# A change to a kernel

A Trainium2 kernel in raw Bass. Each change is traced through the code before it is run; then its result is given, and at the end why.

## The inputs

From the reference program:

~~~python
kernel_name = 'mk_hybrid_d1_jaxref_r8_ab92a6'
~~~

The reference program's inputs, by name, type and shape:

~~~text
L0_attn_a_x: float32 [8, 512, 128]
L0_attn_a_norm_w: float32 [128]
L0_attn_a_in_proj_W: float32 [128, 772]
L0_attn_a_conv_W: float32 [4, 512]
L0_attn_a_conv_b: float32 [512]
L0_attn_a_dt_bias: float32 [4]
L0_attn_a_A_log: float32 [4]
L0_attn_a_D: float32 [4]
L0_attn_a_gnorm_w: float32 [256]
L0_attn_a_zero_W: float32 [128, 256]
L0_attn_a_one_W: float32 [128, 256]
L0_attn_a_fusion_W: float32 [768, 128]
L0_attn_b_Wqkv_w: float32 [384, 128]
L0_attn_b_Wqkv_b: float32 [384]
L0_attn_b_out_w: float32 [128, 128]
L0_attn_b_out_b: float32 [128]
L0_attn_b_distance_decay: float32 [1]
L0_ffn_wqkv: float32 [2, 128, 1536]
L0_ffn_q_scale: float32 [2, 64]
L0_ffn_k_scale: float32 [2, 64]
L0_ffn_wo: float32 [2, 512, 128]
L0_ffn_ln_g: float32 [2, 128]
L0_ffn_ln_b: float32 [2, 128]
L0_ffn_w1: float32 [2, 128, 682]
L0_ffn_b1: float32 [2, 682]
L0_ffn_w2: float32 [2, 341, 128]
L0_ffn_b2: float32 [2, 128]
~~~

## The kernel

This version passes the check below. Parts that the changes do not touch are left out, as marked.

~~~python
import numpy as np
import concourse.bass as bass
from concourse import mybir
F32 = mybir.dt.float32
BF16 = mybir.dt.bfloat16
ALU = mybir.AluOpType
ACT = mybir.ActivationFunctionType
AX = mybir.AxisListType
P = 128
B, L = 8, 512
TPS = L // P
NT = B * TPS
# ... lines 13 to 22 left out
DEPTH = 2
H, DH = 8, 64
INNER = H * DH
WIN = 64
PAIRS = H // 2
SLOTS = TPS
# ... lines 29 to 36 left out
def shape_constants():
    half = np.arange(0, DH, 2, dtype=np.float32)
# ... lines 39 to 44 left out
    scale = base[None, :] ** power[:, None]
    scale = np.concatenate([scale, scale], -1).astype(np.float32)
# ... lines 47 to 65 left out
    def take(self, *shape, dtype=F32):
        n = int(np.prod(shape))
        words = n if dtype == F32 else (n + 1) // 2
        ap = self.tensor[:, self.at:self.at + words]
        if dtype != F32:
            ap = ap.bitcast(dtype)
        self.at += (words + 7) // 8 * 8
        self.high = max(self.high, self.at)
        if len(shape) == 1:
            return ap
        names = " ".join(f"d{i}" for i in range(len(shape)))
        sizes = {f"d{i}": s for i, s in enumerate(shape[:-1])}
        return ap.rearrange(f"p ({names}) -> p {names}", **sizes)
class Steps:
    def __init__(self, eng, sem, per_round, hold=None):
        self.hold = hold
        self.eng, self.sem, self.per_round, self.base, self.n = eng, sem, per_round, 0, 0
# ... lines 83 to 92 left out
def bc(ap, axis, n):
    ap = ap.unsqueeze(axis)
    shape = list(ap.shape)
    shape[axis] = n
    return ap.to_broadcast(shape)
def hybrid_block(nc, a, out):
    from contextlib import ExitStack
    ctx = ExitStack()
    with ctx:
        def sem(name):
            return ctx.enter_context(nc.semaphore(name))
        ctx.enter_context(nc.allow_non_contiguous_dma(reason="small parameters, one per partition"))
        store = ctx.enter_context(nc.sbuf_tensor("store", [P, 52000], F32))
        mem = Arena(store)
        bank = [ctx.enter_context(nc.psum_tensor(f"bank{i}", [P, 512], F32)) for i in range(8)]
# ... lines 108 to 110 left out
        ident, tri_le, tri_gt = tri[:, 0, :], tri[:, 1, :], tri[:, 2, :]
# ... lines 112 to 115 left out
        minus_half = mem.take(64)
        stat_all, mv_all, rstd_all = mem.take(NT, 6), mem.take(NT, 2), mem.take(NT)
        wqkv = mem.take(3 * INNER)
        wo = mem.take(PAIRS, P)
        qk_scale = mem.take(2, DH)
# ... lines 121 to 133 left out
        sq = mem.take(2, INNER)
        straight = mem.take(4, INNER)
        turned = mem.take(4, INNER)
        roped = mem.take(2, INNER)
        rope = mem.take(TPS, 2, 2, DH)
        norm = mem.take(4, H)
        qT = mem.take(PAIRS, P)
        kT = mem.take(PAIRS, WIN + L)
        V = mem.take(SLOTS, INNER)
        VA = mem.take(SLOTS, INNER)
# ... lines 144 to 154 stand in the diff
        frstd = mem.take(2, TPS)
        fn = mem.take(TPS, P)
        fnT = mem.take(2, L)
        gate = mem.take(3, L)
        hidden = mem.take(2, 3, L)
        high = mem.at
        mem.at = mark
# ... lines 162 to 168 left out
        mem.at = max(mem.at, values_end)
# ... lines 170 to 178 left out
        mem.at = mark
# ... lines 180 to 187 left out
        mem.at = max(mem.at, values_end)
# ... lines 189 to 215 left out
        mem.at = max(high, mem.at)
# ... lines 217 to 222 left out
        ff_w = sem("ff_w")
        met = sem("met")
        held = sem("held")
        ln_stat, ln_mv, ln_eps, ln_rstd, ln_ready = sem("ln_stat"), sem("ln_mv"), sem("ln_eps"), sem("ln_rstd"), sem("ln_ready")
# ... lines 227 to 242 stand in the diff
        fvar_done, frstd_done, fn_ready = sem("fvar_done"), sem("frstd_done"), sem("fn_ready")
        fnT_done, fnT_ready, up_done = sem("fnT_done"), sem("fnT_ready"), sem("up_done")
        gate_ready, hidden_ready, down_done, down_added = (
            sem("gate_ready"), sem("hidden_ready"), sem("down_done"), sem("down_added"))
# ... lines 247 to 274 left out
        LN_START, LN_STEPS = 2 - (B - 1), B - 1
        NORM, NORM_A = (1, 3), 2
        ATTN_LOADS, FF_LOADS = 4, 10
        SEQS = B * DEPTH
# ... lines 279 to 284 left out
        def hold(eng):
            eng.sem_inc(held, 1)
# ... lines 287 to 291 left out
        def start_pool(pool):
# ... lines 293 to 299 left out
            nc.gpsimd.tensor_copy(causal_b[:, :, :], bc(tri[:, 3, :], 1, NH)).then_inc(init_done, 1)
# ... lines 301 to 331 left out
        def prepare_decay_act(act):
            act.wait_ge(dd_step, 2)
            nc.scalar.activation(dist, dist, ACT.Exp, scale=rate[:, 2:3]).then_inc(dd_step, 1)
            act.wait_ge(dd_step, 3)
            nc.scalar.activation(decay[:, :], dist, ACT.Copy, scale=float(1.0 / np.sqrt(np.float32(DA))))
        def prepare_dve(dve):
            dve.wait_ge(prep_w, 16 * PREP_LOADS)
            nc.vector.tensor_scalar(rate[:, 1:2], rate[:, 0:1], -1.0, None, ALU.mult).then_inc(dd_step, 1)
# ... lines 340 to 348 left out
        def load_attn(sp, l):
            sp.dma_start(wqkv, a["L0_ffn_wqkv"][bass.ds(l, 1), :, :].rearrange("o p n -> (o p) n")).then_inc(attn_w, 16)
            sp.dma_start(wo, a["L0_ffn_wo"][bass.ds(l, 1), :, :].rearrange("o (b p) n -> p (o b) n", p=P)).then_inc(attn_w, 16)
            for i, name in enumerate(("q_scale", "k_scale")):
                sp.dma_start(qk_scale[:, i, :], a[f"L0_ffn_{name}"][bass.ds(l, 1), :].to_broadcast([P, DH])).then_inc(attn_w, 16)
        def load_ff(sp, l):
# ... lines 355 to 361 left out
            for half in range(2):
                at = half * HID
                sp.dma_start(b1[:, half, 0:2], a["L0_ffn_b1"][bass.ds(l, 1), at:at + 2 * P].rearrange("o (b p) -> p (o b)", p=P)).then_inc(ff_w, 16)
                sp.dma_start(b1[0:n, half, 2:3], a["L0_ffn_b1"][bass.ds(l, 1), at + 2 * P:at + HID].rearrange("o p -> p o")).then_inc(ff_w, 16)
# ... lines 366 to 382 left out
        def first_x(pe, q):
            for j in range(TPS):
                pe.wait_ge(y_in[j], (48 if j else 32) * (q + 1))
                nc.tensor.transpose(bank[1][:, j * P:(j + 1) * P], yq[:, j, :], ident).then_inc(xT_done, 1)
        def first_qk(pe, q, j):
# ... lines 388 to 390 left out
            for i in range(2):
                pe.wait_ge(rot_done, 8 * q + 2 * j + i + 1)
                nc.tensor.matmul(bank[i][:, :], hT[:, j * P:(j + 1) * P], wqkv[:, i * INNER:(i + 1) * INNER],
                                 start=True, stop=True).then_inc(qk_done, 1)
        def first_v(pe, q, j):
            pe.wait_ge(v_ready, 4 * q + j + 1)
            nc.tensor.matmul(bank[2][:, :], hT[:, j * P:(j + 1) * P], wqkv[:, 2 * INNER:3 * INNER],
                             start=True, stop=True).then_inc(v_done, 1)
        def first_squares(act, q, j):
            n = 4 * q + j
            for i in range(2):
                act.wait_ge(qk_done, 2 * n + i + 1)
                if i == 0:
                    act.wait_ge(ss_done, n + 1)
                nc.scalar.activation(sq[:, i, :], bank[i][:, :], ACT.Square).then_inc(sq_done, 1)
# ... lines 406 to 411 stand in the diff
                nc.vector.tensor_copy(hT[:, j * P:(j + 1) * P], bank[1][:, j * P:(j + 1) * P]).then_inc(hT_ready, 1)
        def first_rotate(dve, q, j):
            if j == 0:
                dve.wait_ge(tab_ready, 6 * (q // B + 1))
            for i in range(2):
# ... lines 417 to 419 left out
                nc.vector.tensor_tensor(straight[:, at, :].rearrange("p (h d) -> p h d", d=DH),
                                        bank[i][:, :].rearrange("p (h d) -> p h d", d=DH),
                                        bc(rope[:, j, i, 0, :], 1, H), ALU.mult)
                src = bank[i][:, :].rearrange("p (h u d) -> p h u d", u=2, d=DH // 2)[:, :, ::-1, :]
                dst = turned[:, at, :].rearrange("p (h u d) -> p h u d", u=2, d=DH // 2)
                nc.vector.tensor_tensor(dst, src, bc(rope[:, j, i, 1, :].rearrange("p (u d) -> p u d", u=2), 1, H),
                                        ALU.mult).then_inc(rot_done, 1)
            n = 4 * q + j
            flat = norm[:, 2 * j:2 * j + 2, :].rearrange("p i h -> p (i h)")
            dve.wait_ge(roped_done, 2 * n + 2)
            nc.vector.tensor_reduce(flat, sq[:, :, :].rearrange("p i (h d) -> p (i h) d", d=DH), AX.X, ALU.add).then_inc(ss_done, 1)
            dve.wait_ge(ss_done, n + 2)
            nc.vector.tensor_scalar(flat, flat, 1e-24, None, ALU.max).then_inc(clip_done, 1)
        def rope_table(i):
            half = DH // 2
            nc.gpsimd.tensor_tensor(rope[:, :, i, 0, :], rope_base[:, :, i, 0, :], bc(qk_scale[:, i, :], 1, TPS),
                                    ALU.mult).then_inc(tab_ready, 1)
            for u in range(2):
                at, frm = slice(u * half, (u + 1) * half), slice((1 - u) * half, (2 - u) * half)
                nc.gpsimd.tensor_tensor(rope[:, :, i, 1, at], rope_base[:, :, i, 1, at], bc(qk_scale[:, i, frm], 1, TPS),
                                        ALU.mult).then_inc(tab_ready, 1)
        def transformer_sp(sp, call):
            norm = NORM[call]
            def shift_values(q, j):
                n = 4 * q + j
                sp.wait_ge(v_ready, n + 2)
                sp.dma_start(VA[WIN:P, j, :], V[0:WIN, j, :]).then_inc(va_in[j], 16)
                if j < TPS - 1:
                    sp.wait_ge(o_done, n + SLOTS - 2)
                    sp.dma_start(VA[0:WIN, j + 1, :], V[WIN:P, j, :]).then_inc(va_in[j], 16)
            for l in range(DEPTH):
                q0 = l * B + call * SEQS
                for s in range(0, B - 1):
                    if l == 0:
                        sp.wait_ge(ln_ready, B * norm + s + 2)
# ... lines 455 to 483 left out
        def transformer_pe(pe, call):
            def x_transpose(q, j, first):
# ... lines 486 to 488 left out
                nc.tensor.transpose(bank[1 if first else 2][:, j * P:(j + 1) * P], yq[:, j, :], ident).then_inc(xT_done, 1)
# ... lines 490 to 501 left out
            def qk_transpose(q, j):
                for i in range(2):
                    pe.wait_ge(roped_done, 8 * q + 2 * j + i + 5)
                    for b in range(PAIRS):
                        last = nc.tensor.transpose(bank[5 + i][:, b * P:(b + 1) * P], roped[:, i, b * P:(b + 1) * P], ident)
                    last.then_inc(qkT_done, 1)
            def scores(q, j, ff_ahead=False):
                n2 = 8 * q + 2 * j
                if ff_ahead:
                    pe.wait_ge(down_added, q + 1)
                pe.wait_ge(qT_ready, n2 + 2)
                pe.wait_ge(exp_done, n2 + 2)
                hold(pe)
                for e in range(2):
                    rows = slice(e * DH, (e + 1) * DH)
                    for half in range(2):
                        first = 1 if j == 0 and half == 0 else 0
                        nc.tensor.matmul(bank[3 + e][half * WIN:(half + 1) * WIN, :], ident_b[rows, rows],
                                         band_b[rows, first, :, :].rearrange("p b w -> p (b w)"),
                                         start=True, stop=False, skip_group_check=True)
                for b in range(PAIRS):
                    for e in range(2):
                        rows = slice(e * DH, (e + 1) * DH)
                        for half in range(2):
                            last = nc.tensor.matmul(bank[3 + e][half * WIN:(half + 1) * WIN, b * P:(b + 1) * P],
                                                    qT[rows, b, half * WIN:(half + 1) * WIN],
                                                    kT[rows, b, j * P + half * WIN:(j + 1) * P + half * WIN],
                                                    start=False, stop=(b == PAIRS - 1), skip_group_check=True)
                        if b == PAIRS - 1:
# ... lines 531 to 537 stand in the diff
                    last = nc.tensor.transpose(bank[5 + e][:, b * P:(b + 1) * P], prob[:, e, b, :], ident)
                last.then_inc(pT_done, 1)
            def weigh_values(q, j):
# ... lines 541 to 560 stand in the diff
                    last = nc.tensor.matmul(bank[7][:, 0:P], oT[:, b, :], wo[:, b, :],
                                            start=(b == 0), stop=(b == PAIRS - 1))
                last.then_inc(wo_done, 1)
            def attention_sequence(q, before, more, ff_ahead=False):
                for j in range(TPS):
                    prev = (q, j - 1) if j else (q - 1, TPS - 1)
                    has_prev = before or j > 0
                    nxt = (q, j + 1) if j < 3 else (q + 1, 0)
                    ahead = (q, 3) if j == 0 else (q + 1, j - 1)
                    has_next, has_ahead = more or j < 3, more or j == 0
                    scores(q, j, ff_ahead and j == 0)
                    if has_prev:
                        weigh_values(*prev)
                    if more or j < 2:
# ... lines 575 to 587 stand in the diff
                    if more:
                        x_transpose(q + 1, j, False)
            def ff_normed(q, first=False):
                pe.wait_ge(fn_ready, q + 1)
                if first:
                    pe.wait_ge(v_ready, 4 * q + 4 * B + 1)
                for j in range(TPS):
                    last = nc.tensor.transpose(bank[2][:, j * P:(j + 1) * P], fn[:, j, :], ident)
                last.then_inc(fnT_done, 1)
            def ff_up(q, i, odd, first=False):
# ... lines 598 to 600 left out
                if first and i == 0:
                    pe.wait_ge(exp_done, 8 * (q + B) + 2)
                if first and i == 1:
                    pe.wait_ge(pT_ready, 8 * (q + B))
                pe.wait_ge(hidden_ready, 3 * q + i + 1)
                for half in (1, 0):
                    to = bank[3 + 2 * ((odd + i) % 2) + half][0:n, :]
                    nc.tensor.matmul(to, w1[:, half * HID + at:half * HID + at + n], fnT[:, odd, :],
# ... lines 609 to 626 left out
            def ff_rounds(q0, l):
                new = l < DEPTH - 1
                q1 = q0 + B
# ... lines 630 to 657 left out
                if new:
                    project_v(q1, 1, False)
                    qk_transpose(q1, 0)
                    for i in range(2):
                        project_qk(q1, 2, i)
            for l in range(DEPTH):
                q0 = l * B + call * SEQS
# ... lines 665 to 680 left out
                attention_sequence(q0, False, True, l > 0)
                for s in range(1, B - 1):
                    attention_sequence(q0 + s, True, True)
                attention_sequence(q0 + (B - 1), True, False)
                ff_normed(q0, True)
# ... lines 686 to 692 stand in the diff
                ff_rounds(q0, l)
        def transformer_act(act, call):
            def squares(q, j):
                n = 4 * q + j
                for i in range(2):
                    act.wait_ge(qk_done, 2 * n + i + 1)
                    if i == 0:
                        act.wait_ge(ss_done, n + 1)
                    nc.scalar.activation(sq[:, i, :], bank[i][:, :], ACT.Square).then_inc(sq_done, 1)
            def copy_v(q, j):
                n = 4 * q + j
                act.wait_ge(v_done, n + 1)
                act.wait_ge(o_done, n + 1)
                nc.scalar.activation(V[:, j, :], bank[2][:, :], ACT.Copy).then_inc(v_ready, 1)
            def copy_qkT(q, j):
                n2 = 8 * q + 2 * j
                act.wait_ge(qkT_done, n2 + 3)
                nc.scalar.activation(qT[:, :, :].rearrange("p b t -> p (b t)"), bank[5][:, :], ACT.Copy).then_inc(qT_ready, 1)
                act.wait_ge(qkT_done, n2 + 4)
                nc.scalar.activation(kT[:, :, WIN + j * P:WIN + (j + 1) * P], bank[6][:, :].rearrange("p (b t) -> p b t", b=PAIRS),
                                     ACT.Copy).then_inc(qT_ready, 1)
            def exps(q, j, e):
                n2 = 8 * q + 2 * j
# ... lines 716 to 731 stand in the diff
                    if more or j < 2:
# ... lines 733 to 746 stand in the diff
                act.wait_ge(up_done, 6 * q + 2 * i + 1)
                nc.scalar.activation(gate[0:n, i, :], bank[4 + 2 * ((odd + i) % 2)][0:n, :], ACT.Gelu,
                                     bias=b1[0:n, 1, i:i + 1]).then_inc(gate_ready, 1)
            def ff_affine(q, odd):
                act.wait_ge(fnT_done, q + 1)
                nc.scalar.activation(fnT[:, odd, :], bank[2][:, :], ACT.Identity, scale=ln_gb[:, 0:1],
                                     bias=ln_gb[:, 1:2]).then_inc(fnT_ready, 1)
            def ff_rounds(q0, l):
                new = l < DEPTH - 1
                q1 = q0 + B
                for s in range(B):
                    q, odd = q0 + s, s % 2
                    ff_gate(q, 0, odd)
                    if new and s == B - 1:
                        squares(q1, 0)
# ... lines 762 to 767 left out
                    ff_gate(q, 1, odd)
                    if new and s == B - 1:
                        copy_v(q1, 0)
                    ff_gate(q, 2, odd)
# ... lines 772 to 780 stand in the diff
                    copy_qkT(q0, 0)
                attention_sequence(q0, False, True)
                for s in range(1, B - 1):
                    attention_sequence(q0 + s, True, True)
                attention_sequence(q0 + (B - 1), True, False)
# ... lines 786 to 798 left out
        def norm_gather(dve, n, slot, count=TPS):
            dve.wait_ge(ln_stat, n)
            hold(dve)
# ... lines 802 to 804 left out
        def norm_rstd(pool, n, slot, count=TPS):
# ... lines 806 to 810 left out
            nc.gpsimd.tensor_tensor(r, r, minus_half[:, 0:count], ALU.pow).then_inc(ln_rstd, 1)
        def norm_apply(dve, n, s, slot, tiles=range(TPS)):
            dve.wait_ge(ln_rstd, n)
            for i in tiles:
                t, m = bass.ds(4 * s + i, 1), bass.ds(slot + i, 1)
                last = nc.vector.tensor_scalar(Y[:, t, :].rearrange("p o d -> p (o d)"), X[:, t, :].rearrange("p o d -> p (o d)"),
                                               mv_all[:, m, 0], rstd_all[:, m], ALU.subtract, ALU.mult)
            if tiles[-1] == TPS - 1:
                last.then_inc(ln_ready, 1)
        def transformer_dve(dve, call):
# ... lines 821 to 823 left out
            def rotate(q, j, i):
                n2, at = 8 * q + 2 * j, 2 * (j % 2) + i
                dve.wait_ge(sq_done, n2 + i + 1)
                dve.wait_ge(roped_done, n2 + i + 1)
                nc.vector.tensor_tensor(straight[:, at, :].rearrange("p (h d) -> p h d", d=DH),
                                        bank[i][:, :].rearrange("p (h d) -> p h d", d=DH),
                                        bc(rope[:, j, i, 0, :], 1, H), ALU.mult)
                src = bank[i][:, :].rearrange("p (h u d) -> p h u d", u=2, d=DH // 2)[:, :, ::-1, :]
                dst = turned[:, at, :].rearrange("p (h u d) -> p h u d", u=2, d=DH // 2)
                nc.vector.tensor_tensor(dst, src, bc(rope[:, j, i, 1, :].rearrange("p (u d) -> p u d", u=2), 1, H),
                                        ALU.mult).then_inc(rot_done, 1)
            def square_sums(q, j):
                n = 4 * q + j
                flat = norm[:, 2 * (j % 2):2 * (j % 2) + 2, :].rearrange("p i h -> p (i h)")
                dve.wait_ge(roped_done, 2 * n + 2)
                nc.vector.tensor_reduce(flat, sq[:, :, :].rearrange("p i (h d) -> p (i h) d", d=DH), AX.X, ALU.add).then_inc(ss_done, 1)
                dve.wait_ge(ss_done, n + 2)
                nc.vector.tensor_scalar(flat, flat, 1e-24, None, ALU.max).then_inc(clip_done, 1)
            def maxima(q, j, e):
# ... lines 843 to 858 stand in the diff
                nc.vector.tensor_tensor(y, bank[7][:, 0:P], y, ALU.add).then_inc(wo_added, 1)
            def attention_sequence(s, q, before, more, norm_more=False, ff_from=None):
                for j in range(TPS):
                    if ff_from is not None and j in (1, 2):
                        ff_stats(ff_from + j - 1, j - 1)
                    if ff_from is not None and j == 3:
                        ff_normalize(ff_from, 0, ff_from == 0)
                    has_prev = before or j > 0
                    prev = (q, j - 1) if j else (q - 1, TPS - 1)
                    if j and more:
                        take_x(q + 1, j - 1, False)
                    if j == 0 and before:
# ... lines 871 to 884 stand in the diff
                        norm_sums(dve, s + 2, FIRST)
                    if norm_more and j == 1:
                        norm_gather(dve, LN_START + LN_STEPS * NORM[call] + 2 + s, FIRST)
                    if norm_more and j > 1:
                        norm_apply(dve, LN_START + LN_STEPS * NORM[call] + 2 + s, s + 2, FIRST, range(2 * j - 4, 2 * j - 2))
            def ff_stats(q, odd):
# ... lines 891 to 893 left out
                last.then_inc(fstat_done, 1)
                dve.wait_ge(fstat_done, q + 1)
                hold(dve)
# ... lines 897 to 899 left out
            def ff_normalize(q, odd, first=False):
# ... lines 901 to 903 left out
                for j in range(TPS):
                    last = nc.vector.tensor_scalar(fn[:, j, :], fq[:, odd, j, :], fmv[:, odd, j, 0:1],
                                                   frstd[:, odd, j:j + 1], ALU.subtract, ALU.mult)
                last.then_inc(fn_ready, 1)
            def ff_product(q, i, odd):
# ... lines 909 to 911 left out
                nc.vector.scalar_tensor_tensor(out=hidden[0:n, odd, i, :], in0=bank[3 + 2 * ((odd + i) % 2)][0:n, :],
                                               scalar=b1[0:n, 0, i:i + 1], in1=gate[0:n, i, :],
                                               op0=ALU.add, op1=ALU.mult).then_inc(hidden_ready, 1)
# ... lines 915 to 924 left out
            def ff_rounds(q0, l):
                new = l < DEPTH - 1
                decayed = call == 0 and not new
                q1, n = q0 + B, LN_START + LN_STEPS * NORM_A + 1
                for s in range(B):
# ... lines 930 to 938 left out
                    if new and s == B - 1:
                        dve.wait_ge(tab_ready, 6 * (l + 1 + (call * DEPTH + 1)))
                        rotate_tile(q1, 0)
# ... lines 942 to 948 left out
                    if new and s == B - 1:
                        square_sums(q1, 0)
# ... lines 951 to 954 left out
                    if new and s == B - 2:
                        for j in range(TPS):
                            take_x(q1, j, True)
                ff_product(q0 + (B - 1), 2, 1)
                if new:
                    rotate_tile(q1, 1)
                    square_sums(q1, 1)
                ff_add(B - 1, q0 + (B - 1), bank[3], not new)
            for l in range(DEPTH):
                q0 = l * B + call * SEQS
                attention_sequence(0, q0, False, True, l == 0)
# ... lines 966 to 972 stand in the diff
                ff_rounds(q0, l)
        def transformer_pool(pool, call):
            def add_turned(q, j, i):
# ... lines 976 to 986 stand in the diff
                    pool.wait_ge(norm_done, 4 * q + j + 1)
                pool.wait_ge(add_done, n2 + i + 1)
                pool.wait_ge(qkT_done, n2 + i + 1)
                nc.gpsimd.tensor_tensor(roped[:, i, :].rearrange("p (h d) -> p h d", d=DH),
                                        straight[:, at, :].rearrange("p (h d) -> p h d", d=DH),
                                        bc(norm[:, at, :], 2, DH), ALU.mult).then_inc(roped_done, 1)
# ... lines 993 to 1003 stand in the diff
                        norm_rstd(pool, LN_START + LN_STEPS * NORM[call] + 2 + s, FIRST)
            def pre_add(s):
                i = bass.ds(4 * s, TPS)
                nc.gpsimd.tensor_tensor(X[:, i, :], X[:, i, :], Y[:, i, :], ALU.add).then_inc(pre_added, 1)
            def ff_rstd(q, odd):
                pool.wait_ge(fvar_done, q + 1)
                hold(pool)
                r = frstd[:, odd, :]
                nc.gpsimd.tensor_scalar(r, fmv[:, odd, :, 1], EPS, None, ALU.add).then_inc(feps_done, 1)
                pool.wait_ge(feps_done, q + 1)
                nc.gpsimd.tensor_tensor(r, r, minus_half[:, 0:TPS], ALU.pow).then_inc(frstd_done, 1)
            for l in range(DEPTH):
                q0 = l * B + call * SEQS
# ... lines 1017 to 1019 left out
                    pool.wait_ge(attn_w, (l + (call * DEPTH + 1)) * (16 * ATTN_LOADS))
                    rope_table(0)
                    rope_table(1)
# ... lines 1023 to 1030 stand in the diff
                    if call == 0 and last_layer and s == 3:
                        norm_rstd(pool, LN_START + LN_STEPS * NORM_A + 1, 0, FIRST)
                    if last_layer:
                        pre_add(s)
# ... lines 1035 to 1040 left out
        def transformer_zeros(pool):
            nc.gpsimd.memset(kT[:, :, 0:WIN], 0.0)
            nc.gpsimd.memset(VA[0:WIN, 0, :], 0.0).then_inc(zeros_done, 1)
        def decayed_x(pe):
            pe.wait_ge(ln_ready, B * NORM_A + 1)
            for j in range(TPS):
                last = nc.tensor.transpose(bank[1][:, j * P:(j + 1) * P], Y[:, j, :], ident)
# ... lines 1048 to 1057 left out
        def decayed_with_bias(act, t):
            act.wait_ge(aqk_done, t + 1)
            nc.scalar.activation(afull[:, t, :], bank[1][:, :], ACT.Identity, bias=bqk[:, t:t + 1])
            nc.scalar.activation(apart[:, t, 0, :], bank[1][:, :], ACT.Identity, bias=bqk[:, t:t + 1]).then_inc(afull_ready, 1)
# ... lines 1062 to 1076 left out
        def decayed_combine(sp, t, half):
# ... lines 1078 to 1080 left out
            for x in range(PARTS):
                rows = to[x * PARTS * DA:(x + 1) * PARTS * DA, heads, :].rearrange("r h n -> r (h n)")
                sp.dma_start(rows, bc(parts[x], 0, PARTS) if t == 0 else parts).then_inc(combos_in[half], 16)
# ... lines 1084 to 1093 left out
        def decayed_sp(sp):
            load_ff(sp, 0)
            for q in range(0, B - 1):
                for half in range(2):
                    sp.wait_ge(combos_in[half], (q + 1) * (16 * COMBOS))
# ... lines 1099 to 1222 left out
        def decayed_act(act):
# ... lines 1224 to 1226 left out
            def with_bias(q, t):
                act.wait_ge(aqk_done, 2 * q + t + 1)
                nc.scalar.activation(afull[:, t, :], bank[7][:, :], ACT.Identity, bias=bqk[:, t:t + 1])
                nc.scalar.activation(apart[:, t, 0, :], bank[7][:, :], ACT.Identity, bias=bqk[:, t:t + 1]).then_inc(afull_ready, 1)
            def exps(q, h):
                for c in range(TPS):
# ... lines 1233 to 1235 left out
                    nc.scalar.activation(AT[:, h % 4, c, :], bank[SCORE_BANKS + (64 * q + 4 * h + c) % TURN_BANKS][:, :], ACT.Exp, scale=-1.0).then_inc(aexp_done, 1)
# ... lines 1237 to 1257 left out
            sequence(0, False, True)
            for q in range(1, B - 1):
                sequence(q, True, True)
            sequence(B - 1, True, False)
# ... lines 1262 to 1270 stand in the diff
                    dve.wait_ge(at_done, 64 * q + 4 * h + 4)
                dve.wait_ge(score_done, 64 * q + 4 * h + t + 1)
                hold(dve)
                off = (TPS - 1 - t) * P
                nc.vector.tensor_tensor_reduce(out=S[:, h % 4, t, :], in0=bank[(64 * q + 4 * h + t) % SCORE_BANKS][:, :], in1=decay[:, off:off + L],
                                               scale=1.0, scalar=-3.0e38, op0=ALU.mult, op1=ALU.max,
                                               accum_out=amax[:, h % 4, t:t + 1]).then_inc(scaled_done, 1)
            def take_values(q):
                dve.wait_ge(av_done, q + 1)
                nc.vector.tensor_tensor(AV[:, :, :, 0:DA], bank[7][:, :].rearrange("p (c h d) -> p c h d", c=TPS, d=DA),
                                        bc(bv[:, :].rearrange("p (h d) -> p h d", d=DA), 1, TPS), ALU.add).then_inc(av_ready, 1)
            def divide(q, g):
                dve.wait_ge(ao_done, 4 * q + g + 1)
                o = bank[6][:, :].rearrange("p (t i r) -> p t i r", t=TPS, i=4)
                nc.vector.reciprocal(ainv[:, :, :], o[:, :, :, DA]).then_inc(ainv_done, 1)
                dve.wait_ge(ainv_done, 4 * q + g + 1)
                to = ao[:, :, 32 * g:32 * g + 32].rearrange("p t (i d) -> p t i d", d=DA)
                nc.vector.tensor_tensor(to, o[:, :, :, 0:DA], bc(ainv[:, :, :], 3, DA), ALU.mult).then_inc(ao_ready, 1)
# ... lines 1289 to 1293 left out
            def sequence(q, before, more, norm_more=False, norm_next=False):
# ... lines 1295 to 1326 left out
        def decayed_pool(pool):
# ... lines 1328 to 1331 left out
            def add_bias(s):
                pool.wait_ge(ln_ready, B * NORM_A + s + 1)
                i = bass.ds(4 * s, TPS)
                nc.gpsimd.tensor_tensor(X[:, i, :], X[:, i, :], bc(bout[:, :], 1, TPS), ALU.add).then_inc(bias_added, 1)
            def subtract_max(q, h, t):
# ... lines 1337 to 1339 left out
                nc.gpsimd.tensor_scalar(s_, s_, -1.0, amax[:, h % 4, t:t + 1], ALU.mult, ALU.add).then_inc(shifted_done, 1)
# ... lines 1341 to 1373 left out
        def norm_rms(pool, n, s, slot, count=TPS):
# ... lines 1375 to 1378 left out
            nc.gpsimd.tensor_tensor(r, rstd, rstd, ALU.mult).then_inc(rms_step, 1)
            pool.wait_ge(rms_step, 4 * n - 3)
            hold(pool)
            nc.gpsimd.tensor_tensor(r, r, mv_all[:, slot:slot + count, 1], ALU.mult).then_inc(rms_step, 1)
# ... lines 1383 to 1387 left out
            nc.gpsimd.tensor_tensor(r2_all[:, bass.ds(4 * s, count)], r, minus_half[:, 0:count], ALU.pow).then_inc(rms_step, 1)
# ... lines 1389 to 1576 left out
        def mamba_act(act):
            def take_xnT(r, odd):
                act.wait_ge(mxT_done, r + 1)
                nc.scalar.activation(xnT[:, odd, :], bank[1][:, :], ACT.Copy, scale=norm_w).then_inc(xnT_ready, 1)
            def begin_conv(r, b, frm, first=False):
# ... lines 1582 to 1584 left out
                nc.scalar.activation(conv[:, b, :], frm[:, :], ACT.Identity, scale=conv_w[:, b, CONV - 1:CONV],
                                     bias=conv_b[:, b:b + 1]).then_inc(conv_begun, 1)
# ... lines 1587 to 1591 left out
            def softplus(r):
                act.wait_ge(dt_step, 6 * r + 3)
                nc.scalar.activation(dt_neg[:, :, :], dt_neg[:, :, :], ACT.Exp).then_inc(act_dt, 1)
                act.wait_ge(act_dt, 2 * r + 1)
                nc.scalar.activation(dt_neg[:, :, :], dt_neg[:, :, :], ACT.Ln, bias=1.0).then_inc(act_dt, 1)
# ... lines 1597 to 1601 left out
            def tile_a(q, j):
# ... lines 1603 to 1608 left out
                nc.scalar.activation(ew[:, j % 2, :, :].rearrange("p i h -> p (i h)"), bank[4][:, 0:3 * NH], ACT.Exp).then_inc(ew_ready, 1)
                act.wait_ge(seg_done, n + 1)
                nc.scalar.activation(LT[:, :, :].rearrange("p h t -> p (h t)"), bank[3][:, :], ACT.Exp).then_inc(lt_ready, 1)
            def tile_square(q, j):
                n = 4 * q + j
                act.wait_ge(g_ready, n + 1)
                nc.scalar.activation(gsq[:, :], gated[:, j % 2, :], ACT.Square, accum_out=gss[:, j % 2, :]).then_inc(gss_done, 1)
# ... lines 1616 to 1644 left out
            nc.scalar.activation(a_neg, a_neg, ACT.Exp).then_inc(m_folded, 1)
# ... lines 1646 to 1652 left out
                sequence(2 * s + 1, 1, True, True, True)
                sequence(2 * s + 2, 0, True, True, True)
            sequence(B - 3, 1, True, True, True)
            sequence(B - 2, 0, True, True, False)
# ... lines 1657 to 1666 stand in the diff
                dve.wait_ge(xnT_ready, r + 1)
                nc.vector.tensor_tensor_scan(cumT[:, odd, :], ones_l, xnT[:, odd, :], 0.0, ALU.mult, ALU.add).then_inc(cum_ready, 1)
            def convolve(r, b, frm, taps):
                steps = Steps(dve, conv_step, 12)
                steps.base, steps.n = r, 3 * b + taps[0] - 1
                for k in taps:
# ... lines 1673 to 1676 left out
                    steps.did(nc.vector.scalar_tensor_tensor(
                        out=conv[:, b, k:L], in0=frm[:, 0:L - k], scalar=conv_w[:, b, CONV - 1 - k:CONV - k],
                        in1=conv[:, b, k:L], op0=ALU.mult, op1=ALU.add))
# ... lines 1680 to 1695 left out
            def tile_a(q, j):
                n = 4 * q + j
                dve.wait_ge(lt_ready, n + 2)
                nc.vector.tensor_tensor(MT[:, j % 2, :, :], LT[:, :, :], bc(bank[4][:, P:2 * P], 1, NH), ALU.mult).then_inc(mm_ready, 1)
            def tile_b(q, j):
# ... lines 1701 to 1705 left out
                if j:
                    nc.vector.tensor_tensor(inter.rearrange(heads, d=HD), bank[6][:, 0:DI].rearrange(heads, d=HD),
                                            bc(ew[:, j % 2, 0, :], 2, HD), ALU.mult).then_inc(mix_step, 1)
                    if not last_tile:
                        nc.vector.tensor_tensor(state.rearrange(heads, d=HD), state.rearrange(heads, d=HD),
                                                bc(ew[:, j % 2, 2, :], 2, HD), ALU.mult).then_inc(mix_step, 1)
# ... lines 1712 to 1721 left out
            def tile_c(q, j):
                n = 4 * q + j
                dve.wait_ge(grs_done, n + 1)
                nc.vector.tensor_scalar(gnormed[:, j % 2, :], gated[:, j % 2, :], gss[:, j % 2, :], None, ALU.mult).then_inc(gn_ready, 1)
# ... lines 1726 to 1771 left out
            nc.vector.tensor_scalar(a_neg, a_neg, -1.0, None, ALU.mult).then_inc(m_clip, 1)
# ... lines 1773 to 1789 left out
        def mamba_pool(pool):
            heads = "p (h d) -> p h d"
            def stage(r, first, early=False):
# ... lines 1793 to 1796 left out
                nc.gpsimd.tensor_tensor(mseq[:, :, :], Y[:, bass.ds(4 * r, TPS), :], bc(r2_all[:, bass.ds(4 * r, TPS)], 2, P),
                                        ALU.mult).then_inc(m_staged, 1)
# ... lines 1799 to 1816 left out
            def spread(q, odd, j):
                nc.gpsimd.tensor_tensor(arep[:, j % 2, :, :], bc(tri_le, 1, NH), bc(da[:, odd, j, :], 2, P), ALU.mult).then_inc(arep_ready, 1)
            def tile_a(q, odd, j):
# ... lines 1820 to 1822 left out
                nc.gpsimd.tensor_tensor(xdt[:, j % 2, :].rearrange(heads, d=HD), x, bc(dt[:, odd, j, :], 2, HD), ALU.mult).then_inc(xdt_ready, 1)
                pool.wait_ge(ew_ready, n + 1)
                pool.wait_ge(xdt_ready, n + 1)
                nc.gpsimd.tensor_tensor(xw[:, j % 2, :].rearrange(heads, d=HD), xdt[:, j % 2, :].rearrange(heads, d=HD),
                                        bc(ew[:, j % 2, 1, :], 2, HD), ALU.mult).then_inc(xw_ready, 1)
                nc.gpsimd.tensor_tensor(xD[:, j % 2, :].rearrange(heads, d=HD), x, bc(d_skip, 2, HD), ALU.mult).then_inc(xd_ready, 1)
            def tile_gate(q, odd, j):
# ... lines 1830 to 1836 left out
                nc.gpsimd.tensor_tensor(g, g, zs[:, odd, j, :], ALU.mult).then_inc(g_ready, 1)
            def tile_scale(q, j):
# ... lines 1839 to 1842 left out
                nc.gpsimd.tensor_scalar(r, r, 1.0 / DI, EPS, ALU.mult, ALU.add).then_inc(grs_step, 1)
                pool.wait_ge(grs_step, n + 1)
                nc.gpsimd.tensor_tensor(r, r, minus_half[:, 0:1], ALU.pow).then_inc(grs_done, 1)
# ... lines 1846 to 1975 left out
~~~

## The check

Each version is built for the chip and then run in the instruction-level simulator with its race detector on. The run must end, and the outputs must be finite and agree with the reference within bounds. A version can fail by a data race, a semaphore race, a deadlock, NaN or inf, wrong values, a read of memory that it has not written, or a refusal by the build. The simulator fills memory that was never written with NaN and refuses most reads of bytes that still belong to an earlier tile.

## Change 1, to the kernel above

~~~diff
--- before.py
+++ after.py
@@ -144,11 +144,10 @@
         values_end = mem.at
         prob = mem.take(2, PAIRS, P)
         probT = mem.take(2, PAIRS, P)
-        onorm = mem.take(INNER)
         oT = mem.take(PAIRS, P)
         nmax = mem.take(2, PAIRS)
-        psums = mem.take(H)
-        pinv = mem.take(H)
+        psums = mem.take(2, PAIRS)
+        pinv = mem.take(2, PAIRS)
         fq = mem.take(2, TPS, P)
         fstat = mem.take(2, TPS, 6)
         fmv = mem.take(2, TPS, 2)
@@ -227,16 +226,16 @@
         rms_step, zeros_done, fold_w = sem("rms_step"), sem("zeros_done"), sem("fold_w")
         pre_added, bias_added = sem("pre_added"), sem("bias_added")
         init_done = sem("init_done")
-        clip_done, pinv_done, fstat_done, feps_done = sem("clip_done"), sem("pinv_done"), sem("fstat_done"), sem("feps_done")
+        clip_done, fstat_done, feps_done = sem("clip_done"), sem("fstat_done"), sem("feps_done")
         y_in = [sem(f"y_in{i}") for i in range(TPS)]
         xT_done, hT_ready = sem("xT_done"), sem("hT_ready")
         qk_done, v_done, sq_done = sem("qk_done"), sem("v_done"), sem("sq_done")
-        ss_done, norm_done = sem("ss_done"), sem("norm_done")
+        ss_done, log_done, norm_done = sem("ss_done"), sem("log_done"), sem("norm_done")
         rot_done, add_done, roped_done = sem("rot_done"), sem("add_done"), sem("roped_done")
         qkT_done, qT_ready, v_ready, tab_ready = sem("qkT_done"), sem("qT_ready"), sem("v_ready"), sem("tab_ready")
         sim_done, max_done, exp_done = sem("sim_done"), sem("max_done"), sem("exp_done")
-        pT_done, pT_ready, o_done, onorm_ready = sem("pT_done"), sem("pT_ready"), sem("o_done"), sem("onorm_ready")
-        oT_done, oT_ready = sem("oT_done"), sem("oT_ready")
+        pT_done, pT_ready, o_done, oT_ready = sem("pT_done"), sem("pT_ready"), sem("o_done"), sem("oT_ready")
+        pinv_done, scaled_p = [sem("pinv_done0"), sem("pinv_done1")], [sem("scaled_p0"), sem("scaled_p1")]
         va_in = [sem(f"va_in{i}") for i in range(SLOTS)]
         wo_done, wo_added = sem("wo_done"), sem("wo_added")
         f_in = [sem("f_in0"), sem("f_in1")]
@@ -406,6 +405,12 @@
         def first_copy_v(act, q, j):
             act.wait_ge(v_done, 4 * q + j + 1)
             nc.scalar.activation(V[:, j, :], bank[2][:, :], ACT.Copy).then_inc(v_ready, 1)
+        def inverse_lengths(act, q, j):
+            flat = norm[:, 2 * (j % 2):2 * (j % 2) + 2, :].rearrange("p i h -> p (i h)")
+            act.wait_ge(clip_done, 4 * q + j + 1)
+            nc.scalar.activation(flat, flat, ACT.Ln).then_inc(log_done, 1)
+            act.wait_ge(log_done, 4 * q + j + 1)
+            nc.scalar.activation(flat, flat, ACT.Exp, scale=-0.5).then_inc(norm_done, 1)
         def first_take(dve, q):
             dve.wait_ge(xT_done, 4 * q + 2 * TPS)
             for j in range(TPS):
@@ -531,7 +536,7 @@
                             last.then_inc(sim_done, 1)
             def prob_transpose(q, j, e, more):
                 n2 = 8 * q + 2 * j
-                pe.wait_ge(exp_done, n2 + e + 3)
+                pe.wait_ge(scaled_p[e], 4 * q + j + 1)
                 if more:
                     pe.wait_ge(qT_ready, n2 + e + 3)
                 for b in range(PAIRS):
@@ -541,20 +546,15 @@
                 n2 = 8 * q + 2 * j
                 pe.wait_ge(wo_added, 4 * q + j + 1)
                 pe.wait_ge(va_in[j], (32 if j < TPS - 1 else 16) * (q + 1))
-                for e in range(2):
-                    pe.wait_ge(pT_ready, n2 + e + 1)
-                    for b in range(PAIRS):
-                        h = 2 * b + e
-                        for half, v in ((0, VA), (1, V)):
-                            last = nc.tensor.matmul(bank[7][half * WIN:(half + 1) * WIN, h * DH:(h + 1) * DH],
-                                                    probT[:, e, b, half * WIN:(half + 1) * WIN], v[:, j, h * DH:(h + 1) * DH],
+                pe.wait_ge(pT_ready, n2 + 2)
+                for b in range(PAIRS):
+                    for half, v in ((0, VA), (1, V)):
+                        for e in range(2):
+                            h = 2 * b + e
+                            last = nc.tensor.matmul(bank[7][e * DH:(e + 1) * DH, b * P + half * WIN:b * P + (half + 1) * WIN],
+                                                    v[:, j, h * DH:(h + 1) * DH], probT[:, e, b, half * WIN:(half + 1) * WIN],
                                                     start=True, stop=True, skip_group_check=True)
                 last.then_inc(o_done, 1)
-            def o_transpose(q, j):
-                pe.wait_ge(onorm_ready, 4 * q + j + 1)
-                for b in range(PAIRS):
-                    last = nc.tensor.transpose(bank[7][:, b * P:(b + 1) * P], onorm[:, b * P:(b + 1) * P], ident)
-                last.then_inc(oT_done, 1)
             def project_out(q, j):
                 pe.wait_ge(oT_ready, 4 * q + j + 1)
                 for b in range(PAIRS):
@@ -575,13 +575,11 @@
                         project_v(*((q, j + 2) if j < 2 else (q + 1, j - 2)), more or j == 0)
                     if has_next:
                         qk_transpose(*nxt)
-                    if has_prev:
-                        o_transpose(*prev)
-                    prob_transpose(q, j, 0, has_next)
                     if has_ahead:
                         project_qk(*ahead, 0)
                     if has_prev:
                         project_out(*prev)
+                    prob_transpose(q, j, 0, has_next)
                     if has_ahead:
                         project_qk(*ahead, 1)
                     prob_transpose(q, j, 1, has_next)
@@ -686,7 +684,6 @@
                 weigh_values(q0 + (B - 1), TPS - 1)
                 pe.wait_ge(ff_w, (l + (call * DEPTH + 1)) * (16 * FF_LOADS))
                 ff_up(q0, 0, 0, True)
-                o_transpose(q0 + (B - 1), TPS - 1)
                 ff_up(q0, 1, 0, True)
                 project_out(q0 + (B - 1), TPS - 1)
                 pe.wait_ge(wo_added, 4 * (q0 + B) + 1)
@@ -716,16 +713,15 @@
                 act.wait_ge(max_done, n2 + e + 1)
                 act.wait_ge(pT_done, n2 + e + 1)
                 for b in range(PAIRS):
-                    h = 2 * b + e
                     last = nc.scalar.activation(prob[:, e, b, :], bank[3 + e][:, b * P:(b + 1) * P], ACT.Exp,
-                                                bias=nmax[:, e, b:b + 1], accum_out=psums[:, h:h + 1])
+                                                bias=nmax[:, e, b:b + 1], accum_out=psums[:, e, b:b + 1])
                 last.then_inc(exp_done, 1)
             def copy_pT(q, j, e):
                 act.wait_ge(pT_done, 8 * q + 2 * j + e + 3)
                 nc.scalar.activation(probT[:, e, :, :].rearrange("p b t -> p (b t)"), bank[5 + e][:, :],
                                      ACT.Copy).then_inc(pT_ready, 1)
             def copy_oT(q, j):
-                act.wait_ge(oT_done, 4 * q + j + 1)
+                act.wait_ge(o_done, 4 * q + j + SLOTS + 1)
                 nc.scalar.activation(oT[:, :, :].rearrange("p b t -> p (b t)"), bank[7][:, :], ACT.Copy).then_inc(oT_ready, 1)
             def attention_sequence(q, before, more):
                 for j in range(TPS):
@@ -733,14 +729,16 @@
                         ahead = (q, j + 2) if j < 2 else (q + 1, j - 2)
                         squares(*ahead)
                     exps(q, j, 0)
-                    if more or j < 2:
-                        copy_v(*ahead)
-                    if more or j < 3:
-                        copy_qkT(*((q, j + 1) if j < 3 else (q + 1, 0)))
                     if before or j:
                         copy_oT(*((q, j - 1) if j else (q - 1, TPS - 1)))
                     exps(q, j, 1)
+                    if more or j < 3:
+                        copy_qkT(*((q, j + 1) if j < 3 else (q + 1, 0)))
+                    if more or j < 2:
+                        copy_v(*ahead)
                     copy_pT(q, j, 0)
+                    if more or j < 2:
+                        inverse_lengths(act, *ahead)
                     copy_pT(q, j, 1)
             def ff_gate(q, i, odd):
                 at, n = HB[i]
@@ -772,9 +770,12 @@
                     if call == 0 and not new and s == 5:
                         decayed_with_bias(act, 1)
                 if new:
+                    nc.scalar.preload_act_table_set("natural_log_exp_and_others")
+                    inverse_lengths(act, q1, 0)
                     squares(q1, 1)
                     copy_v(q1, 1)
                     copy_qkT(q1, 0)
+                    inverse_lengths(act, q1, 1)
             for l in range(DEPTH):
                 q0 = l * B + call * SEQS
                 if l == 0:
@@ -843,16 +844,12 @@
                 dve.wait_ge(sim_done, 8 * q + 2 * j + e + 1)
                 nc.vector.tensor_reduce(nmax[:, e, :], bank[3 + e][:, :].rearrange("p (b w) -> p b w", w=P),
                                         AX.X, ALU.max, negate=True).then_inc(max_done, 1)
-            def inverse_sums(q, j):
-                dve.wait_ge(exp_done, 8 * q + 2 * j + 4)
-                nc.vector.reciprocal(pinv[:, :], psums[:, :]).then_inc(pinv_done, 1)
-            def take_o(q, j):
-                n = 4 * q + j
-                dve.wait_ge(o_done, n + SLOTS + 1)
-                dve.wait_ge(pinv_done, n + 1)
-                nc.vector.tensor_tensor(onorm[:, :].rearrange("p (h d) -> p h d", d=DH),
-                                        bank[7][:, :].rearrange("p (h d) -> p h d", d=DH), bc(pinv[:, :], 2, DH),
-                                        ALU.mult).then_inc(onorm_ready, 1)
+            def inverse_sums(q, j, e):
+                dve.wait_ge(exp_done, 8 * q + 2 * j + e + 3)
+                nc.vector.reciprocal(pinv[:, e, :], psums[:, e, :]).then_inc(pinv_done[e], 1)
+            def scale_probs(q, j, e):
+                dve.wait_ge(pinv_done[e], 4 * q + j + 1)
+                nc.vector.tensor_tensor(prob[:, e, :, :], prob[:, e, :, :], bc(pinv[:, e, :], 2, P), ALU.mult).then_inc(scaled_p[e], 1)
             def add_out(s, q, j):
                 dve.wait_ge(wo_done, 4 * q + j + 1)
                 y = Y[:, bass.ds(4 * s + j, 1), :].rearrange("p o d -> p (o d)")
@@ -871,14 +868,15 @@
                         take_x(q, TPS - 1, False)
                     maxima(q, j, 0)
                     maxima(q, j, 1)
-                    if has_prev:
-                        take_o(*prev)
                     if more or j < 2:
                         ahead = (q, j + 2) if j < 2 else (q + 1, j - 2)
                         rotate(*ahead, 0)
+                    inverse_sums(q, j, 0)
+                    if more or j < 2:
                         rotate(*ahead, 1)
                         square_sums(*ahead)
-                    inverse_sums(q, j)
+                    inverse_sums(q, j, 1)
+                    scale_probs(q, j, 1)
                     if has_prev:
                         add_out(s if j else s - 1, *prev)
                     if norm_more and j == 0:
@@ -966,7 +964,6 @@
                 for s in range(1, B - 1):
                     attention_sequence(s, q0 + s, True, True, l == 0 and s < B - 2)
                 attention_sequence(B - 1, q0 + (B - 1), True, False, False, q0)
-                take_o(q0 + (B - 1), TPS - 1)
                 dve.wait_ge(ff_w, (l + (call * DEPTH + 1)) * (16 * FF_LOADS))
                 ff_normalize(q0 + 1, 1)
                 add_out(B - 1, q0 + (B - 1), TPS - 1)
@@ -976,11 +973,9 @@
                 at = 2 * (j % 2) + i
                 pool.wait_ge(rot_done, 8 * q + 2 * j + i + 3)
                 nc.gpsimd.tensor_tensor(straight[:, at, :], straight[:, at, :], turned[:, at, :], ALU.add).then_inc(add_done, 1)
-            def inverse_norms(q, j):
-                flat = norm[:, 2 * (j % 2):2 * (j % 2) + 2, :].rearrange("p i h -> p (i h)")
-                pool.wait_ge(clip_done, 4 * q + j + 1)
-                hold(pool)
-                nc.gpsimd.tensor_tensor(flat, flat, minus_half[:, 0:2 * H], ALU.pow).then_inc(norm_done, 1)
+            def scale_probs(q, j):
+                pool.wait_ge(pinv_done[0], 4 * q + j + 1)
+                nc.gpsimd.tensor_tensor(prob[:, 0, :, :], prob[:, 0, :, :], bc(pinv[:, 0, :], 2, P), ALU.mult).then_inc(scaled_p[0], 1)
             def normalize(q, j, i):
                 n2, at = 8 * q + 2 * j, 2 * (j % 2) + i
                 if i == 0:
@@ -993,11 +988,13 @@
             def finish_qk(q, j):
                 add_turned(q, j, 0)
                 add_turned(q, j, 1)
-                inverse_norms(q, j)
                 normalize(q, j, 0)
                 normalize(q, j, 1)
-            def attention_sequence(s, q, more, norm_more=False):
+            def attention_sequence(s, q, more, norm_more=False, ff_from=None):
                 for j in range(TPS):
+                    if ff_from is not None and j == 3:
+                        ff_rstd(ff_from, 0)
+                    scale_probs(q, j)
                     if more or j < 2:
                         finish_qk(*((q, j + 2) if j < 2 else (q + 1, j - 2)))
                     if norm_more and j == 1:
@@ -1023,8 +1020,7 @@
                 finish_qk(q0, 0)
                 finish_qk(q0, 1)
                 for s in range(B):
-                    attention_sequence(s, q0 + s, s < B - 1, l == 0 and s < B - 2)
-                ff_rstd(q0, 0)
+                    attention_sequence(s, q0 + s, s < B - 1, l == 0 and s < B - 2, q0 if s == B - 1 else None)
                 ff_rstd(q0 + 1, 1)
                 for s in range(B - 2):
                     ff_rstd(q0 + s + 2, s % 2)
@@ -1262,9 +1258,12 @@
             first_squares(act, SEQS, 0)
             copy_oT(B - 1, 3)
             first_copy_v(act, SEQS, 0)
+            nc.scalar.preload_act_table_set("natural_log_exp_and_others")
+            inverse_lengths(act, SEQS, 0)
             first_squares(act, SEQS, 1)
             copy_out(B - 1)
             first_copy_v(act, SEQS, 1)
+            inverse_lengths(act, SEQS, 1)
         def decayed_dve(dve):
             def scale_scores(q, h, t):
                 if t == 0:
@@ -1657,10 +1656,12 @@
             sequence(B - 1, 1, True, False, False)
             tile_square(B - 1, TPS - 2)
             tile_gT(B - 1, TPS - 2)
+            inverse_lengths(act, 0, 0)
             first_copy_v(act, 0, 0)
             first_squares(act, 0, 1)
             tile_square(B - 1, TPS - 1)
             first_copy_v(act, 0, 1)
+            inverse_lengths(act, 0, 1)
             tile_gT(B - 1, TPS - 1)
         def mamba_dve(dve):
             def cumulate(r, odd):
~~~

### Trace

1. Hunks in order.
- Arena: `onorm` (512 words) goes; `psums` and `pinv` become `[2, PAIRS]`, 8 words each as before.
- Semaphores: `pinv_done`, `onorm_ready`, `oT_done` go; `log_done`, `pinv_done[2]`, `scaled_p[2]` arrive.
- `inverse_lengths` is new on ACT (Ln, then Exp, in place on `norm`).
- PE: `prob_transpose` waits on `scaled_p[e]`. `weigh_values` swaps its operands and writes bank 7 transposed. `o_transpose` is gone, and `project_out` precedes `prob_transpose(.., 0)`.
- ACT: `exps` writes `psums[:, e, b]`; `copy_oT` waits on `o_done`; the order inside a tile changes; a table preload and the `inverse_lengths` calls are added.
- DVE: `take_o` is gone; `inverse_sums` is split by e; `scale_probs` covers e=1.
- Pool: `inverse_norms` is gone; `scale_probs` covers e=0; `ff_rstd(q0, 0)` moves inside the last sequence.
- Ends of decayed and mamba on ACT: two `inverse_lengths` calls each.

2. Does the transposed product land where `project_out` reads it? `v[:, j, h*DH:(h+1)*DH]` is stationary, K=128, M=64; `probT[:, e, b, half]` is moving, N=64. The output is bank 7 rows e*64 to e*64+63, columns b*128+half*64 onward. With h=2b+e, row e*64+d of block b is element b*128+e*64+d of the inner axis, which is what the old transpose of `onorm[:, b*P:(b+1)*P]` gave. `wo[:, b, :]` holds the same rows. The start partitions 0 and 64 are legal. Every matmul has start=True and nothing accumulates, so the bits that one clears for another do no harm (the Trainium skill on PSUM says that bits, not data, are cleared). Values agree.

3. Bank 7 handover. `weigh_values(q,j)` waits `wo_added >= 4q+j+1`, the previous tile's `add_out`. `o_done` carries an offset of 4, seen in the removed `take_o` wait n+SLOTS+1. For tile (0,0), `copy_oT` waits 5; for (3,2) it waits 19, its own increment. `project_out` waits `oT_ready`, then `add_out` waits `wo_done`. Could `copy_oT` overwrite `oT` while the previous `project_out` reads it? The chain `o_done(n)` after `wo_added(n-1)` after `wo_done(n-1)` forbids it.

4. `prob`, `psums`, `pinv`. For tile 0, e=0, exp_done reaches 3; `inverse_sums(q,j,0)` waits 3; `pinv_done[0]` becomes 1; Pool waits 1 and raises `scaled_p[0]` to 1; PE waits 1. For e=1, `exp_done` 4 leads to `pinv_done[1]` 1 and `scaled_p[1]` 1, with a wait between reciprocal and product on DVE. The next tile's `exps` waits `pT_done >= n2+e+1`, with offset 2 the previous transpose of the same e, which followed `scaled_p[e]`. That orders the new write of `prob` and `psums` after the Pool or DVE product. `pinv[:, e]` is rewritten only after the next `exp_done`, hence after Pool's read. `pinv_done[e]` and `scaled_p[e]` each have one producer in queue order, so no semaphore race appears on them.

5. Banks 5 and 6 and `probT`. `prob_transpose` still waits `qT_ready >= n2+e+3`. `weigh_values(prev)` waits `pT_ready >= n2+2`, both copies, before `qk_transpose(nxt)` rewrites the banks. `copy_pT` waits for transposes that PE issues after `weigh_values(prev)`; matmuls complete in program order.

6. `norm`. DVE clips and signals `clip_done`; ACT runs Ln, waits `log_done >= 4q+j+1`, then Exp with scale -0.5; Pool's `normalize` waits `norm_done`. Next use of the slot is `square_sums` two tiles later, behind `roped_done >= 2n+2`. Calls cover tiles 0 and 1 at mamba's end, 2 and 3 at j=0,1, the next sequence at j=2,3, the next layer in `ff_rounds`, and SEQS=16 at decayed's end (wait 65). The count has no gap. The clip at 1e-24 gives Ln about -55 and Exp about 1e12, finite. The functions share one named set, as the Trainium skill on ScalarE says.

7. Deadlock inside a middle tile. PE: scores, `weigh_values(prev)`, `project_v`, `qk_transpose(nxt)`, `project_qk(.,0)`, `project_out(prev)`, transpose 0, `project_qk(.,1)`, transpose 1. `project_qk(.,0)` needs `rotate(ahead,0)`, which needs squares, first in ACT's tile. `project_out` needs `copy_oT`, after exps 0 only. Transpose 0 needs Pool's product (from `inverse_sums` 0), and `copy_qkT`, after exps 1. `project_qk(.,1)` needs `rotate(ahead,1)`, after exps 0. Transpose 1 needs DVE's product after `square_sums`, whose `roped_done` is of the current tile, made earlier by Pool. ACT's `inverse_lengths` waits for `clip_done`, which needs no `copy_pT`. Pool's `normalize(ahead)` waits for it and for `qk_transpose(nxt)`. No cycle.

8. Last sequence. DVE at j=3 begins with `ff_normalize(q0,0)`, needing Pool's `ff_rstd`. Would Pool be stuck in `scale_probs(q,3)`, which needs DVE's later `inverse_sums`? `if ff_from is not None and j == 3: ff_rstd(ff_from, 0)` stands before it, and `fvar_done` comes from DVE's j=1. That closes it. On PE the last tile has `weigh_values` before both `ff_up` calls and `project_out`, so `copy_oT` is met in either ACT order.

9. Layer change. ACT: `inverse_lengths(q1,0)`, squares 1, `copy_v`, `copy_qkT(q1,0)`, `inverse_lengths(q1,1)`. `copy_qkT` needs roped tile 0, thus norm tile 0 only, already given. DVE makes tile 1's clip after squares 1. No cycle.

10. Phase ends. In mamba, `inverse_lengths(act,0,0)` waits for DVE's first clip; `first_squares(act,0,1)` already waits for the same routine's `ss_done`, so the extra dependence is small. `inverse_lengths(act,0,1)` stands before the last `tile_gT`; whether DVE rotates tile 1 without needing that `tile_gT` lies in left-out lines (1773 to 1789). Decayed puts tile 1's call last, behind `copy_out`.

11. Layout. Buffers from `oT` onward move down 512 words; the overlays of the decayed and mamba regions are in left-out lines, so no overlap can be shown. The semaphore count grows by two. Operands are legal: Pool touches only SBUF, and the broadcast `[P,4,128]` matches `prob[:, e]`.

12. Weighing. No printed line gives a race, a wrong count or a cycle. The riskiest new access is Pool's in-place product on `prob[:, 0]`, closed by `pe.wait_ge(scaled_p[e], 4 * q + j + 1)` and the `pT_done` wait in `exps`. What remains is the unseen DVE order at mamba's end and the shifted overlay. The forecast is a pass.

Verdict before the run: it passes the check (chance of passing: 70 in 100).

### Result

The version passed the check.

## Why change 1 passed

A near version deadlocked:

~~~text
DeadlockException: Deadlock detected!
simulate(): machine quiescent with 48 timeline(s) still parked — deadlock:
  core 0 I-20328: parked on SemWait { wait: SyncWait { sync_type: semaphore, id: 142, ant_name: Some("max_done"), wait_mode: sem_ge_imm, wait_value: Some(63), wait_reg: None }, receive_overhead_ns: 4 }
  core 0 I-26969: parked on SemWait { wait: SyncWait { sync_type: semaphore, id: 161, ant_name: Some("frstd_done"), wait_mode: sem_ge_imm, wait_value: Some(1), wait_reg: None }, receive_overhead_ns: 7 }
[cut]
~~~

From that version to this one:

~~~diff
--- before.py
+++ after.py
@@ -991,6 +991,8 @@
                 normalize(q, j, 0)
                 normalize(q, j, 1)
-            def attention_sequence(s, q, more, norm_more=False):
+            def attention_sequence(s, q, more, norm_more=False, ff_from=None):
                 for j in range(TPS):
+                    if ff_from is not None and j == 3:
+                        ff_rstd(ff_from, 0)
                     scale_probs(q, j)
                     if more or j < 2:
@@ -1019,6 +1021,5 @@
                 finish_qk(q0, 1)
                 for s in range(B):
-                    attention_sequence(s, q0 + s, s < B - 1, l == 0 and s < B - 2)
-                ff_rstd(q0, 0)
+                    attention_sequence(s, q0 + s, s < B - 1, l == 0 and s < B - 2, q0 if s == B - 1 else None)
                 ff_rstd(q0 + 1, 1)
                 for s in range(B - 2):
~~~

The easiest place to break is the last sequence of a layer. Pool's new `scale_probs(q, j)` waits on `pinv_done[0]`. DVE raises that only after `maxima`, and at j == 3 DVE first runs `ff_normalize(ff_from, 0, ...)`, which needs Pool's `frstd_done`. Here Pool runs `ff_rstd(ff_from, 0)` at j == 3 before `scale_probs(q, j)`, so both engines go on.

The near version kept `ff_rstd(q0, 0)` after the whole loop. Its message shows `frstd_done` parked at 1, which fits DVE in `ff_normalize` for q = 0. It also shows `max_done` parked at 63, and 8*7 + 2*3 + 0 + 1 = 63 is ACT in `exps(7, 3, 0)`. DVE had not reached `maxima(7, 3, 0)`, so there was no exp and no `inverse_sums(7, 3, 0)`. Pool was then likely held in `scale_probs(7, 3)` at `pinv_done[0]` >= 32, short of `ff_rstd`; that wait lies in the cut part.

The rule comes from the code: each engine's stream blocks in order at a wait, so a result another engine needs must be issued before a wait that depends on what that engine does only after its own wait for that result. Elsewhere, `scaled_p[e]` orders the in-place products before the transposes, and the `pT_done` wait in `exps` protects `prob` from the next tile's write.

On a chip. No chip run of this version is shown, and a pass in the simulator leaves that open.

The trace in hindsight. The forecast was right. Step 8 decided it: it asked whether Pool would stick in `scale_probs(q,3)` and closed that with the `ff_rstd` line that the near version lacks. Step 10 left open the DVE order at mamba's end, and step 11 the shifted overlays; both rested on left-out lines. The pass settles both for the simulator. Step 8's source for `fvar_done` and step 7's waits inside `project_qk` also lie in left-out lines.

To carry over. When a new wait on another engine is put inside a loop, check every result that engine needs from this one that is still issued after the loop, and trace the last trip where the two meet.
